# fp32 source-side table in place of a three-way bf16 split, and per-pair loading of edge lists, weights and one-hot selectors

A Trainium2 kernel in Tile, reviewed for correctness before it was run.

## The reference

~~~python
import numpy as np
import jax
import jax.numpy as jnp
def _softmax(x, axis=-1):
    return jax.nn.softmax(x, axis=axis)
def _gelu(x):
    return jax.nn.gelu(x, approximate=True)
def _silu(x):
    return jax.nn.silu(x)
def _sigmoid(x):
    return jax.nn.sigmoid(x)
def _layernorm(x, axis=-1, eps=1e-05):
    m = jnp.mean(x, axis=axis, keepdims=True)
    v = jnp.var(x, axis=axis, keepdims=True)
    return (x - m) / jnp.sqrt(v + eps)
def _scatter_add(tgt, idx, src, axis=0):
    return tgt.at[idx].add(src)
def _segment_sum(src, seg, n):
    return jax.ops.segment_sum(src, seg, n)
kernel_name = 'mk_gnn_preln_d1_gnn_r8_98e71b'
def setup_inputs(seed: int=0):
    np.random.seed(seed)
    _w = jnp.asarray
    def _rec_inputs():
        import jax
        import jax.numpy as jnp
        _gk = jax.random.key(seed)
        x = -0.0005121 + 1.001 * jax.random.normal(jax.random.fold_in(_gk, 1), (12500, 64), jnp.float32)
        _s = jax.random.randint(jax.random.fold_in(_gk, 2), (100000,), 0, 12500, jnp.int32)
        _d = jax.random.randint(jax.random.fold_in(_gk, 3), (100000,), 0, 12500, jnp.int32)
        _loop = jnp.arange(12500, dtype=jnp.int32)
        src = jnp.concatenate([_s, _d, _loop])
        dst = jnp.concatenate([_d, _s, _loop])
        _o = jnp.argsort(dst, stable=True)
        src = src[_o]
        dst = dst[_o]
        edge_weight1 = jax.random.uniform(jax.random.fold_in(_gk, 12), (212500, 1), jnp.float32, 0.0, 0.999999)
        return (x, src, dst, edge_weight1)
    x, src, dst, edge_weight1 = _rec_inputs()
    def _L0_gnn_setup():
        import jax, jax.numpy as jnp
        import numpy as np
        N_NODES = 6250
        N_EDGES = 100000
        NODE_NF = 64
        HIDDEN_NF = 128
        def _linear_params(key, fan_in, fan_out):
            kw, kb = jax.random.split(key)
            bound = 1.0 / np.sqrt(fan_in)
            W = jax.random.uniform(kw, (fan_in, fan_out), minval=-bound, maxval=bound, dtype=jnp.float32)
            b = jax.random.uniform(kb, (fan_out,), minval=-bound, maxval=bound, dtype=jnp.float32)
            return (W, b)
        key = jax.random.key(seed)
        ks = jax.random.split(key, 8)
        h = jax.random.normal(ks[0], (N_NODES, NODE_NF), dtype=jnp.float32)
        row = jax.random.randint(ks[1], (N_EDGES,), 0, N_NODES)
        col = jax.random.randint(ks[2], (N_EDGES,), 0, N_NODES)
        dist = jax.random.uniform(ks[3], (N_EDGES, 1), dtype=jnp.float32)
        eW1, eb1 = _linear_params(ks[4], 2 * NODE_NF + 1, HIDDEN_NF)
        eW2, eb2 = _linear_params(ks[5], HIDDEN_NF, HIDDEN_NF)
        nW1, nb1 = _linear_params(ks[6], HIDDEN_NF + NODE_NF, HIDDEN_NF)
        nW2, nb2 = _linear_params(ks[7], HIDDEN_NF, NODE_NF)
        return {'h': h, 'row': row, 'col': col, 'dist': dist, 'eW1': eW1, 'eb1': eb1, 'eW2': eW2, 'eb2': eb2, 'nW1': nW1, 'nb1': nb1, 'nW2': nW2, 'nb2': nb2}
    _L0_gnn_all = _L0_gnn_setup()
    _L0_gnn_in = {k: v for k, v in _L0_gnn_all.items() if k in ('eW1', 'eb1', 'eW2', 'eb2', 'nW1', 'nb1', 'nW2', 'nb2')}
    del _L0_gnn_all
    return {'x': x, 'src': src, 'dst': dst, 'edge_weight1': edge_weight1, 'L0_gnn_eW1': _L0_gnn_in['eW1'], 'L0_gnn_eb1': _L0_gnn_in['eb1'], 'L0_gnn_eW2': _L0_gnn_in['eW2'], 'L0_gnn_eb2': _L0_gnn_in['eb2'], 'L0_gnn_nW1': _L0_gnn_in['nW1'], 'L0_gnn_nb1': _L0_gnn_in['nb1'], 'L0_gnn_nW2': _L0_gnn_in['nW2'], 'L0_gnn_nb2': _L0_gnn_in['nb2']}
def reference(x, src, dst, edge_weight1, L0_gnn_eW1, L0_gnn_eb1, L0_gnn_eW2, L0_gnn_eb2, L0_gnn_nW1, L0_gnn_nb1, L0_gnn_nW2, L0_gnn_nb2):
    import jax
    import jax.numpy as jnp
    def _L0_gnn_ref(h, row, col, dist, eW1, eb1, eW2, eb2, nW1, nb1, nW2, nb2):
        import jax, jax.numpy as jnp
        import numpy as np
        N_NODES = 6250
        N_EDGES = 100000
        NODE_NF = 64
        HIDDEN_NF = 128
        def _linear_params(key, fan_in, fan_out):
            kw, kb = jax.random.split(key)
            bound = 1.0 / np.sqrt(fan_in)
            W = jax.random.uniform(kw, (fan_in, fan_out), minval=-bound, maxval=bound, dtype=jnp.float32)
            b = jax.random.uniform(kb, (fan_out,), minval=-bound, maxval=bound, dtype=jnp.float32)
            return (W, b)
        edge_in = jnp.concatenate([h[row], h[col], dist], axis=1)
        e = jax.nn.silu(edge_in @ eW1 + eb1)
        e = jax.nn.silu(e @ eW2 + eb2)
        agg = jax.ops.segment_sum(e, row, num_segments=h.shape[0])
        node_in = jnp.concatenate([h, agg], axis=1)
        out = jax.nn.silu(node_in @ nW1 + nb1) @ nW2 + nb2
        return out
    h = jnp.maximum(_layernorm(x, axis=-1), 0.0)
    x = x + _L0_gnn_ref(h, src, dst, edge_weight1, L0_gnn_eW1, L0_gnn_eb1, L0_gnn_eW2, L0_gnn_eb2, L0_gnn_nW1, L0_gnn_nb1, L0_gnn_nW2, L0_gnn_nb2)
    return x
_drawn_inputs = setup_inputs
def setup_inputs(seed=0):
    import zlib
    import numpy as np
    out = dict(_drawn_inputs(seed))
    spreads = {}
    factors = {'edge_weight1': 43.543, 'L0_gnn_eb1': 2.706, 'L0_gnn_nb1': 4.602}
    for name, (base, spread) in spreads.items():
        noise = np.random.default_rng([zlib.crc32(name.encode()), seed]).standard_normal(out[name].shape)
        drawn = base * np.exp(spread * noise) if base else spread * noise
        out[name] = jnp.asarray(drawn.astype(out[name].dtype))
    for name, factor in factors.items():
        out[name] = (out[name] * factor).astype(out[name].dtype)
    return out
~~~

## The kernel before

This version passed the check below.

Parts that the change does not touch are left out, as marked.

~~~python
import itertools
from contextlib import ExitStack
import concourse.bass as bass
import concourse.tile as tile
from concourse import mybir
from concourse._compat import with_exitstack
from concourse.masks import make_identity
F32 = mybir.dt.float32
F16 = mybir.dt.float16
BF16 = mybir.dt.bfloat16
I32 = mybir.dt.int32
AF = mybir.ActivationFunctionType
OP = mybir.AluOpType
AX = mybir.AxisListType
PSUM = bass.MemoryType.PSUM
DRAM = bass.MemoryType.DRAM
P = 128
L = 125
WL = 48
HB = 64
BLK = 1024
HALF = BLK // 2
TB = BLK // P
PAIR = 2 * BLK
G = 4
W = 144
EPS = 1e-5
LEVELS = [(1, 18, 0), (1, 32, 0), (2, 58, 32), (2, 79, 96), (2, 101, 96), (2, 123, 96), (2, 145, 96), (2, 166, 128)]
LEVELS += [(1, 188, 0), (1, 199, 0), (2, 208, 192)]
ENDS = [P * sum(n for n, _, _ in LEVELS[: w + 1]) for w in range(len(LEVELS))]
SURE = [end - spare for end, (_, _, spare) in zip(ENDS, LEVELS)]
ROWS = ENDS[-1]
CAP = ROWS // P
MID = ROWS // 2
FIRST = 4
ZP, ZB = 96, 5
FILL0, FILL_EACH, FILL_LATE = 22, 2, 8
AFTER = mybir.DependencyInfo(mybir.DependencyClass.Sync, mybir.DependencyReason.DATA)
def rows_of(ap, parts):
    return bass.AP(tensor=ap.tensor, offset=ap.offset, ap=[[0, parts], [1, ap.shape[-1]]])
@with_exitstack
def tile_gnn(ctx: ExitStack, tc: tile.TileContext, x, src, dst, ew, eW1, eb1, eW2, eb2, nW1, nb1, nW2, nb2, out):
    nc = tc.nc
    N, D = x.shape
    H = eW2.shape[0]
    E = src.shape[0]
    assert D == 64 and H == P and N % L == 0
    NB = N // L
    assert NB % G == 0 and NB <= P
    NP = -(-E // PAIR)
    LAST = E - (NP - 1) * PAIR
    PAD = PAIR - LAST
    assert LEVELS[-1][1] == -(-E // BLK) and PAD < BLK
    const = ctx.enter_context(tc.tile_pool(name="const", bufs=1))
    dram = ctx.enter_context(tc.tile_pool(name="dram", bufs=1, space=DRAM))
    q = dram.tile([(NB * CAP + 1) * P, W], F32, name="q")
    zeros = const.tile([ZP, P * G * W // ZP], F32, name="zeros")
# ... lines 58 to 67 left out
    def fill(w, B, r):
# ... lines 69 to 73 left out
        filled[w].append(i.name)
    def rows16(dma, to, of):
        for part in (slice(0, 112), slice(112, L)):
            dma(to[part], of[part])
    CH = 12
    NE, EARLY = 16, 30
    x_rows = x.rearrange("(l b) d -> l b d", b=NB)
    ident = const.tile([P, P], F32, name="ident")
    make_identity(nc, ident)
    identb = const.tile([P, P], BF16, name="identb")
    nc.vector.tensor_copy(identb, ident)
    part_i = const.tile([P, 1], I32, name="part_i")
    nc.gpsimd.iota(part_i, pattern=[[0, 1]], base=0, channel_multiplier=1)
    part = const.tile([P, 1], F32, name="part")
    nc.vector.tensor_copy(part, part_i)
    part1 = const.tile([P, 1], F32, name="part1")
    nc.vector.tensor_scalar(part1, part, 1.0, None, op0=OP.add)
    nodes_i = const.tile([P, L], I32, name="nodes_i")
    nc.gpsimd.iota(nodes_i, pattern=[[1, L]], base=1, channel_multiplier=0)
    nodes1 = const.tile([P, L], F32, name="nodes1")
    nc.vector.tensor_copy(nodes1, nodes_i)
    w1 = const.tile([P, 2, H], F32, name="w1")
    w1n = const.tile([P, H], F32, name="w1n")
# ... lines 97 to 100 left out
    eb1b = const.tile([P, H], F32, name="eb1b")
    nc.gpsimd.dma_start(eb1b, rows_of(eb1, P))
    w1d = const.tile([P, H], F32, name="w1d")
    nc.gpsimd.dma_start(w1d, rows_of(eW1[2 * D : 2 * D + 1, :], P))
    w2 = const.tile([P, H], F32, name="w2")
    nc.gpsimd.dma_start(w2, eW2)
    w1g = const.tile([P, H], F32, name="w1g")
    nc.gpsimd.dma_start(w1g, nW1[D:, :])
    w2n = const.tile([P, D], F32, name="w2n")
    nc.gpsimd.dma_start(w2n, nW2)
    nb1c = const.tile([P, 1], F32, name="nb1c")
    nc.gpsimd.dma_start(nb1c, bass.AP(tensor=nb1.tensor, offset=nb1.offset, ap=[[1, P], [1, 1]]))
    b2r = const.tile([1, G, H], F32, name="b2r")
    for t in range(G):
        nc.gpsimd.dma_start(b2r[:, t, :], rows_of(eb2, 1))
    eb2r = b2r[:, 0, :]
    nb2b = const.tile([P, D], F32, name="nb2b")
    nc.gpsimd.dma_start(nb2b, rows_of(nb2, P))
    same = const.tile([P, 1], F32, name="same")
    plus = const.tile([P, 1], F32, name="plus")
    nc.vector.tensor_scalar(plus, part, HB - 0.5, None, op0=OP.is_gt)
    nc.vector.scalar_tensor_tensor(same, plus, -float(HB), part, op0=OP.mult, op1=OP.add)
    nc.vector.tensor_scalar(plus, same, float(WL + 1), None, op0=OP.is_equal)
    nc.vector.scalar_tensor_tensor(same, plus, -1e6, same, op0=OP.mult, op1=OP.add)
    ones = const.tile([1, P], F32, name="ones")
    nc.vector.memset(ones, 1.0)
    fours = const.tile([P, 1], F16, name="fours")
    nc.vector.memset(fours, float(G))
    bad = const.tile([P, 2], F32, name="bad")
    nc.vector.memset(bad, 0.0)
    ta = dram.tile([P * NB, 3 * H], BF16, name="ta")
    tb = dram.tile([P * NB, H], F32, name="tb")
    dests = dram.tile([NP, 2, BLK], BF16, name="dests")
    bucks = dram.tile([NP, 2, BLK], BF16, name="bucks")
    tb0 = dram.tile([P * NE, H], F32, name="tb0")
    ta_buckets, tb_buckets = (t.rearrange("(l b) f -> l b f", b=NB) for t in (ta, tb))
    def product(s, hr, ps, tag, to):
        abs_ = []
        for a in range(2):
            half = slice(a * D, (a + 1) * D)
            ab = ps.tile([P, G // 2, H], F32, name="ab", tag=tag)
            for i in range(G // 2):
                nc.tensor.matmul(ab[:, i], hr[half, i, :], w1[half, s, :], start=True, stop=True)
            abs_.append(ab)
        for a in range(2):
            nc.scalar.copy(to.rearrange("l (i a) h -> l a i h", a=2)[:, a], abs_[a])
    hd = dram.tile([P, NB // 2, P], F32, name="hd")
    bkE = const.tile([P, 2 * TB, NP], F32, name="bkE")
    locE = const.tile([P, 2 * TB, NP], F32, name="locE")
    base_i = const.tile([1, 4, NP], I32, name="base_i")
    NW = 4
    wins = [const.tile([P, 2, H], F32, name=f"win{i}") for i in range(NW)]
    for win in wins:
        nc.vector.memset(win, 0.0)
        for a in range(2):
            for i, row in enumerate((w1d, eb1b)):
                at = a * HB + WL + i
                nc.gpsimd.dma_start(win[at : at + 1, a, :], row[:1, :])
    out_rows = out.rearrange("(l b) d -> l b d", b=NB)
    def nodes_in(B, sb):
        b = B * G
        xr = sb.tile([L, G, D], F32, name="xr")
        rows16(nc.sync.dma_start, xr, x_rows[:, b : b + G, :])
        nc.gpsimd.tensor_tensor(xr, xr, nb2b[:L, None, :].to_broadcast([L, G, D]), op=OP.add)
        hr = sb.tile([P, G // 2, P], F32, name="hrn")
        nc.sync.dma_start(hr, hd[:, b // 2 : b // 2 + G // 2, :])
        return xr, hr
    def nodes(B, xr, hr, ps, sb, tag):
        b = B * G
        zs = sb.tile([P, 2, G // 2, L], F32, name="zs")
        z = [ps.tile([P, G // 2, L], F32, name="z", tag=tag) for _ in range(2)]
        for a in range(2):
            nc.tensor.matmul(z[a], w1g, aggT[:, b + a : b + G : 2, :], start=True, stop=False)
        for a in range(2):
            half = slice(a * D, (a + 1) * D)
            nc.tensor.matmul(z[a], w1n[half, :], hr[half, :, :L], start=False, stop=True)
        for a in range(2):
            nc.scalar.activation(zs[:, a], z[a], AF.Silu, bias=nb1c)
        yield
        o = ps.tile([L, G, D], F32, name="o", tag=tag)
        for t in range(G):
            nc.tensor.matmul(o[:, t, :], zs[:, t % 2, t // 2, :], w2n, start=True, stop=True)
        yield
        os_ = sb.tile([L, G, D], F32, name="os")
        nc.vector.tensor_tensor(os_, o, xr, op=OP.add)
        yield
        rows16(nc.sync.dma_start, out_rows[:, b : b + G, :], os_)
    NQ = 4
    ld = ctx.enter_context(tc.tile_pool(name="ld", bufs=4))
    wk = ctx.enter_context(tc.tile_pool(name="wk", bufs=2))
    cnt = ctx.enter_context(tc.tile_pool(name="cnt", bufs=1))
    qsp = ctx.enter_context(tc.tile_pool(name="qs", bufs=8))
    top = ctx.enter_context(tc.tile_pool(name="to", bufs=4))
    with ExitStack() as work:
        mm = work.enter_context(tc.tile_pool(name="mm", bufs=4, space=PSUM))
        p2p = work.enter_context(tc.tile_pool(name="p2", bufs=2, space=PSUM))
        sgp = work.enter_context(tc.tile_pool(name="sg", bufs=1, space=PSUM))
        work.enter_context(
            tc.manual_schedule(
                engines={mybir.EngineType.PE, mybir.EngineType.DVE, mybir.EngineType.Activation, mybir.EngineType.SP}
            )
        )
        CUT = -(-BLK // 3)
        misc = sgp.tile([P, CUT + TB + 1], F32, name="misc")
        run, rank, nil = misc[:NB, :CUT], misc[:, CUT : CUT + TB], misc[:NB, CUT + TB :]
        nc.vector.memset(nil, 0.0)
        oh = cnt.tile([NB, BLK], F16, name="oh")
        carry = []
        blk = {}
        nblocks = -(-E // BLK)
        needed = [min(w for w, (_, end, _) in enumerate(LEVELS) if s < end) for s in range(nblocks)]
        def load_rows(s):
            if s < nblocks:
                p, g = s // 2, s % 2
                r, r2 = dests[p, g], bucks[p, g]
                bc = ld.tile([P, HALF], BF16, name="bc")
                of = bass.AP(tensor=r.tensor, offset=r.offset, ap=[[HALF, 2], [0, HB], [1, HALF]])
                nc.sync.dma_start(bc, of)
                bb = ld.tile([P, BLK], BF16, name="bb")
                nc.sync.dma_start(bb[:112], bass.AP(tensor=r2.tensor, offset=r2.offset, ap=[[0, 112], [1, BLK]]))
                blk[s] = [bc, bb]
        def load(s):
            if s < nblocks:
                p, g = s // 2, s % 2
                win = wins[s % NW]
                table, end = (tb0, NE * P) if s < EARLY else (tb, N)
                assert s < EARLY or len(done_b) == NB // G
                for a in range(2):
                    h = 2 * g + a
                    at = nc.sync.value_load(base_i[:, h, p : p + 1], min_val=0, max_val=end - WL)
                    nc.sync.dma_start(win[a * HB : a * HB + WL, a, :], table[bass.ds(at, WL), :])
                pick = ld.tile([P, HALF], F32, name="pick")
                blk[s] += [win, pick]
            load_rows(s + 1)
        def weights(s):
            if s < nblocks:
                pick = blk[s][3]
                e0 = s * BLK
                if e0 + BLK <= E:
                    of = bass.AP(tensor=ew.tensor, offset=ew.offset + e0, ap=[[HALF, 2], [1, HALF]])
                    nc.sync.dma_start(pick[WL::HB, :], of)
                else:
                    for a in range(2):
                        m = min(HALF, E - e0 - a * HALF)
                        if m > 0:
                            of = bass.AP(tensor=ew.tensor, offset=ew.offset + e0 + a * HALF, ap=[[m, 1], [1, m]])
                            nc.sync.dma_start(pick[a * HB + WL : a * HB + WL + 1, :m], of)
        def count(s):
            if s >= nblocks:
                return
            bc, bb, win, pick = blk[s]
            nc.vector.tensor_scalar(pick, bc, same, plus, op0=OP.is_equal, op1=OP.add)
            nc.vector.tensor_scalar(oh, bb[:NB, :], part[:NB, :], None, op0=OP.is_equal)
            yield
            weights(s)
            own = wk.tile([NB, BLK], F16, name="own")
            blk[s].append(own)
            n = min(BLK, E - s * BLK)
            full = -(-n // P) * P
            for at in range(0, full, CUT):
                m = min(CUT, full - at)
                cols = slice(at, at + m)
                nc.vector.tensor_tensor_scan(
                    run[:, :m], oh[:, cols], nil.to_broadcast([NB, m]), carry[-1] if carry else -1.0 - MID, op0=OP.add, op1=OP.add
                )
                last = min(m, n - at)
                end = run[:, last - 1 : last]
                carry[:] = [end]
                nc.vector.tensor_tensor(own[:, cols], run[:, :m], oh[:, cols], op=OP.mult)
                if at == 0:
                    yield
            limits = [(SURE[w], OP.is_gt) for w in ready_at if s + 1 == ready_at[w]]
            closed = s + 1 == nblocks or needed[s + 1] != needed[s]
            if closed:
                limits.append((SURE[needed[s]], OP.is_lt))
            if s + 1 == nblocks:
                limits.append((ROWS, OP.is_gt))
            u = wk.tile([NB, 1], F32, name="u") if limits else None
            for limit, op in limits:
                nc.vector.tensor_scalar(u, end, float(limit - 1 - MID), None, op0=op)
                nc.vector.tensor_tensor(bad[:NB, 1:2], bad[:NB, 1:2], u, op=OP.add)
            if closed and LEVELS[needed[s]][2]:
                nxt = wk.tile([NB, 1], F32, name="nxt")
# ... lines 284 to 286 left out
        def send(s):
# ... lines 288 to 296 left out
            qps = [mm.tile([P, 2, 2, H], F32, name="qp", tag="mm") for _ in range(2)]
# ... lines 298 to 302 left out
            for i, qp in enumerate(qps):
                qs = qsp.tile([P, 2, 2, W], F32, name="qs")
# ... lines 305 to 311 left out
            for i, same, qs in parts:
                if i == 0:
                    to = top.tile([P, TB], I32, name="to")
# ... lines 315 to 321 left out
                for a in range(2):
                    for t in range(2 * i, 2 * i + 2):
# ... lines 324 to 335 left out
                        for w in filled:
                            if s < ready_at[w]:
                                tc.declare_no_dep(ins, group=f"fills{w}", reason="ranks before the empty slots")
                            for zeroed in filled[w] if s >= ready_at[w] else []:
                                tc.add_manual_dep(ins, zeroed, AFTER)
# ... lines 341 to 345 left out
        def send_all(s0, s1):
            for s in range(s0, s1):
                load(s + 2)
                i, rest = divmod(s - FILL0, FILL_EACH)
                if rest == 0 and 0 <= i < len(fills):
                    fill(*fills[i])
                for j, _ in enumerate(itertools.zip_longest(count(s + 1), send(s))):
# ... lines 353 to 356 left out
        PIECES = 1 + TB // G
        pending = [needed.count(w) for w in range(len(LEVELS))]
        batch, st = {}, {}
        most = max(n for _, _, n in batches)
        def fetch(i):
            if i >= len(batches):
                return
            c, B, n = batches[i]
            assert not any(pending[: c + 1])
            while B not in done_a:
                next(feed)
            at = B * G * ROWS + G * (ENDS[c] - n * P)
            qt = ld2.tile([P, G * most, W], F32, name="qt")
            ins = nc.sync.dma_start(
                qt[:, : G * n, :].rearrange("p j w -> p (j w)"),
                q[at : at + G * n * P, :].rearrange("(p j) w -> p (j w)", p=P),
            ).ins
            for later in range(c + 1, len(LEVELS)):
                tc.declare_no_dep(ins, group=f"rows{later}", reason="these ranks were full before")
            tc.add_manual_dep(ins, last_rows[LEVELS[c][1] - 1].name, AFTER)
            tc.add_to_no_dep_group("loads", ins)
            a3 = ld2.tile([P, G, 3, H], BF16, name="a3")
            nc.sync.dma_start(
                a3.rearrange("l b s f -> l b (s f)"), ta_buckets[:, B * G : B * G + G]
            )
            batch[c, B] = [qt, a3, None]
            if c == len(LEVELS) - 1:
                node_in[B] = nodes_in(B, ndp[0])
        def of(k):
            c, B, n, g = steps[k]
            return batch[c, B], [((g * G + t) % n * G + (g * G + t) // n, (g * G + t) // n) for t in range(G)]
        def s_lr(k):
            (qt, _, _), tiles = of(k)
            loc = qt.rearrange("p j w -> p (j w)").bitcast(BF16)
            lr = mm.tile([P, G, P], F32, name="lr", tag="mm")
            for t, (j, _) in enumerate(tiles):
                at = 2 * (j * W + H) + 1
                nc.tensor.matmul(lr[:L, t, :], loc[:, at : at + 1].to_broadcast([P, L]), identb, start=True, stop=True)
            st[k] = {"lr": lr}
        def s_one_t(k):
            oneT = wk.tile([L, G, P], BF16, name="oneT")
            nc.vector.tensor_scalar(oneT, st[k].pop("lr")[:L], part1[:L, :], None, op0=OP.is_equal)
            st[k]["oneT"] = oneT
        def s_pt(k):
            (qt, a3, _), tiles = of(k)
            oneT = st[k].pop("oneT")
            pt = mm.tile([P, G, P], F32, name="pt", tag="mm")
            for t, (j, _) in enumerate(tiles):
                nc.tensor.matmul(
                    pt[:, t, :], qt[:, j, :H], ident, is_transpose=True, start=t == 0, stop=False, skip_group_check=True
                )
            for b, same in itertools.groupby(range(G), lambda t: tiles[t][1]):
                same = list(same)
                cols = slice(same[0], same[-1] + 1)
                for i in range(3):
                    nc.tensor.matmul(
                        pt[:, cols, :], a3[:L, b, i, :], oneT[:, cols, :], start=False, stop=i == 2, skip_group_check=True
                    )
            e1 = wk.tile([P, G, P], F32, name="e1")
            nc.scalar.activation(e1, pt, AF.Silu)
            st[k]["e1"] = e1
        def s_one(k):
            (qt, _, _), tiles = of(k)
            c, B, n, g = steps[k]
            wide = [P, G // n, n, L]
            loc = qt[:, : G * n, H : H + 1].rearrange("p (j b) w -> p b j w", b=G)
            one = wk.tile([P, G, L], F32, name="one")
            nc.vector.tensor_tensor(
                one.rearrange("p (b j) l -> p b j l", j=n),
                nodes1[:, None, None, :].to_broadcast(wide),
                loc[:, tiles[0][1] : tiles[0][1] + G // n].to_broadcast(wide),
                op=OP.is_equal,
            )
            st[k]["one"] = one
            if g == n - 1:
                fetch(c * (NB // G) + B + NQ)
        def s_bias(k):
            p2 = p2p.tile([P, G, H], F32, name="p2")
            nc.scalar.copy(p2, b2f)
            st[k]["p2"] = p2
        def s_p2(k):
            e1, p2 = st[k].pop("e1"), st[k].pop("p2")
            for t in range(G):
                nc.tensor.matmul(
                    p2[:, t, :], e1[:, t, :], w2, start=False, stop=t == G - 1, skip_group_check=True
                )
            e2 = wk.tile([P, G, H], F32, name="e2")
            nc.scalar.activation(e2, p2, AF.Silu)
            st[k]["e2"] = e2
        def s_seg(k):
            c, B, n, g = steps[k]
            item, tiles = of(k)
            if g == 0:
                item[2] = sgp.tile([P, G, L], F32, name="seg")
# ... lines 451 to 470 left out
        def norm(xs, n):
            xs = xs[:, :n, :]
            wide = [P, n, D]
            mean = fp.tile([P, NE], F32, name="mean")[:, :n]
            nc.vector.tensor_reduce(mean, xs, AX.X, OP.add)
            nc.vector.tensor_scalar(mean, mean, 1.0 / D, None, op0=OP.mult)
            cen = fp1.tile([P, NE, D], F32, name="cen")[:, :n]
# ... lines 478 to 480 left out
            var = fp.tile([P, NE], F32, name="var")[:, :n]
# ... lines 482 to 488 left out
        def turned(xs, g):
            ht = mm.tile([P, G // 2, P], F32, name="ht", tag="mm")
            for i in range(G // 2):
                nc.tensor.transpose(
                    ht[:, i, :], xs[:, g + 2 * i : g + 2 * i + 2, :].rearrange("p j d -> p (j d)"), ident
                )
            hr = fp.tile([P, G // 2, P], F32, name="hr")
            nc.scalar.copy(hr, ht)
            return hr
        def first_rows(g):
            hr = turned(x0, g)
            yield
            got = fp.tile([P, G, H], F32, name="got")
            product(1, hr, mm, "mm", got)
            yield
            nc.scalar.dma_start(tb0.rearrange("(p j) f -> p j f", j=NE)[:, g : g + G, :], got)
            yield
        def loaded(b0, n, xs):
            for part_ in (slice(0, 112), slice(112, L)):
                nc.sync.dma_start(xs[part_, :n, :], x_rows[part_, b0 : b0 + n, :])
            yield
        def normed(b0, n, xs):
# ... lines 511 to 513 left out
        def products(b0, g, xs):
# ... lines 515 to 518 left out
            rows_a = fp.tile([P, G, H], F32, name="rows_a")
            product(0, hr, mm, "mm", rows_a)
            nc.sync.dma_start(hd[:, b // 2 : (b + G) // 2, :], hr)
            yield
            got = fp.tile([P, G, H], F32, name="got")
            product(1, hr, mm, "mm", got)
            parts = fp.tile([P, G, 3, H], BF16, name="parts")
            nc.scalar.copy(parts[:, :, 0, :], rows_a)
            yield
            nc.vector.tensor_tensor(rows_a, rows_a, parts[:, :, 0, :], op=OP.subtract)
            nc.sync.dma_start(tb_buckets[:, b : b + G, :], got)
            done_b.append(b // G)
            yield
            nc.scalar.copy(parts[:, :, 1, :], rows_a)
            yield
            nc.vector.tensor_tensor(parts[:, :, 2, :], rows_a, parts[:, :, 1, :], op=OP.subtract)
            yield
            nc.sync.dma_start(ta_buckets[:, b : b + G, :], parts.rearrange("p b s f -> p b (s f)"))
            done_a.append(b // G)
            yield
        def turns(todo, width):
            todo, doing = [x if type(x) is tuple else (None, x) for x in todo], []
            while todo or doing:
                if todo and len(doing) < width and (todo[0][0] is None or todo[0][0] in ready):
                    doing.append(todo.pop(0)[1])
                for d in list(doing):
                    if next(d, 0) == 0:
                        doing.remove(d)
                    else:
                        yield
        def destinations():
            nc.scalar.copy(f, dstR)
            lim = lp.tile([NP, 1], F32, name="lim")
            nc.vector.tensor_scalar(lim, part[:NP], EARLY / 2 - 0.5, float(N - NE * P), op0=OP.is_gt, op1=OP.mult)
            nc.vector.tensor_scalar(lim, lim, float(NE * P - WL), None, op0=OP.add)
            yield
            nc.vector.tensor_scalar(lo, fv[:, :, 0], lim, None, op0=OP.min)
            for g in range(2):
                nc.vector.tensor_tensor(
                    rowsS[:, g, 0, :].rearrange("p (a e) -> p a e", a=2),
                    fv[:, 2 * g : 2 * g + 2, :],
                    lo[:, 2 * g : 2 * g + 2, None].to_broadcast([NP, 2, HALF]),
                    op=OP.subtract,
                )
            nc.sync.dma_start(dests, rowsS[:, :, 0, :])
            yield
            lot = mm.tile([1, 4, NP], F32, name="lot", tag="mm")
            for g in range(4):
                nc.tensor.transpose(lot[:, g, :], lo[:, g : g + 1], ident[:NP, :NP])
            nc.scalar.copy(base_i, lot)
            yield
        def sources():
            nc.scalar.copy(sf, srcR)
            yield
            nc.vector.tensor_scalar(t, sf, 0.5 - NB / 2, 1.0 / NB, op0=OP.add, op1=OP.mult)
            nc.vector.tensor_scalar(t, t, float(3 * 2**22), None, op0=OP.add)
            nc.vector.tensor_scalar(t, t, -float(3 * 2**22), None, op0=OP.add)
            nc.vector.scalar_tensor_tensor(sf, t, -float(NB), sf, op0=OP.mult, op1=OP.add)
            yield
            nc.scalar.copy(rowsS[:, :, 1, :], sf.rearrange("p (g e) -> p g e", g=2))
            nc.sync.dma_start(bucks, rowsS[:, :, 1, :])
            yield
        def by_edges(of, to):
            for k0 in range(0, 2 * TB, 4):
                tr = mm.tile([P, 4, NP], F32, name="tr", tag="mm")
                for k in range(4):
                    nc.tensor.transpose(tr[:, k, :], of[:, (k0 + k) * P : (k0 + k + 1) * P], ident[:NP, :NP])
                nc.scalar.add(to[:, k0 : k0 + 4, :], tr, 1.0 if to is locE else float(G * MID))
                yield
        def scale(p0, p1):
            v = bkE[:, :, p0:p1]
            q4 = lp.tile([P, 2 * TB, p1 - p0], F32, name="q4", tag=f"q4{p0}")
# ... lines 591 to 596 left out
        def checks():
            ends = lp.tile([NP, 2, 4], F32, name="ends")
            for i, (op, sign, limit) in enumerate(((OP.max, 1.0, WL - 0.5), (OP.min, -1.0, 0.5))):
                nc.vector.tensor_reduce(ends[:, i, :], fv, AX.X, op)
                nc.vector.tensor_tensor(ends[:, i, :], ends[:, i, :], lo, op=OP.subtract)
                nc.vector.tensor_scalar(ends[:, i, :], ends[:, i, :], sign, limit, op0=OP.mult, op1=OP.is_gt)
                yield
            nc.vector.tensor_reduce(bad[:NP, 0:1], ends.rearrange("p i g -> p (i g)"), AX.X, OP.max)
            yield from scale(FIRST, NP)
            yield
        def groups():
            starts = list(range(0, NB, CH))
            size = lambda b0: min(CH, NB - b0)
            of = [(b0, size(b0), xss[i % len(xss)]) for i, b0 in enumerate(starts)]
            todo = [loaded(*of[0]), loaded(*of[1]), normed(*of[0])]
            for i, b0 in enumerate(starts):
                if i + 2 < len(starts):
                    todo.append((b0, loaded(*of[i + 2])))
                todo += [(b0, products(b0, g, of[i][2])) for g in range(0, size(b0), G)]
                if i + 1 < len(starts):
                    todo.insert(len(todo) - size(b0) // G + 1, normed(*of[i + 1]))
            return todo
        done_a, done_b, ready, scaled = [], [], set(), set()
        feeding = ExitStack()
        fp = feeding.enter_context(tc.tile_pool(name="fp", bufs=3, side="right"))
        fp1 = feeding.enter_context(tc.tile_pool(name="fp1", bufs=1, side="right"))
        xss = [fp1.tile([P, CH, D], F32, name=f"xs{i}") for i in range(3)]
        for xs in xss:
            nc.gpsimd.memset(xs, 0.0)
        with tc.tile_pool(name="lists", bufs=1, side="right") as lp:
            x0 = lp.tile([P, NE, D], F32, name="x0")
            nc.sync.dma_start(x0, x[: NE * P, :].rearrange("(p j) d -> p j d", j=NE))
            srcR = lp.tile([NP, PAIR], I32, name="srcR")
            dstR = lp.tile([NP, PAIR], I32, name="dstR")
            f, sf, t = (lp.tile([NP, PAIR], F32, name=n) for n in ("f", "sf", "t"))
            fv = f.rearrange("p (g e) -> p g e", e=HALF)
            lo = lp.tile([NP, 4], F32, name="lo")
            rowsS = lp.tile([NP, 2, 2, BLK], BF16, name="rowsS")
            nc.vector.memset(srcR[96:NP, LAST:], N)
            vec = lambda v, lo_, n, m: bass.AP(tensor=v.tensor, offset=v.offset + lo_, ap=[[m, n], [1, m]])
            for to, v, queue in ((dstR, dst, nc.scalar), (srcR, src, nc.sync)):
                for p0, p1 in ((0, 96), (96, NP - 1)):
                    queue.dma_start(to[p0:p1, :], vec(v, p0 * PAIR, p1 - p0, PAIR))
                queue.dma_start(to[NP - 1 : NP, :LAST], vec(v, (NP - 1) * PAIR, 1, LAST))
            nc.scalar.dma_start(dstR[NP - 1 : NP, LAST:], vec(dst, E - PAD, 1, PAD))
            steps_ = [norm(x0, NE), destinations(), sources()]
            for _ in turns(steps_, 3):
# ... lines 644 to 648 left out
            counting = count(0)
            for i, _ in enumerate(turns([by_edges(sf, bkE)] + [first_rows(g) for g in range(0, NE, G)], 3)):
                if i == 8:
                    list(scale(0, FIRST))
# ... lines 653 to 662 left out
        aggp = ctx.enter_context(tc.tile_pool(name="aggp", bufs=1))
        aggT = aggp.tile([P, NB, L], F32, name="aggT")
        b2f = aggp.tile([P, G, H], F32, name="b2f")
        for _ in range(2):
            p2 = p2p.tile([P, G, H], F32, name="p2")
            nc.tensor.matmul(p2, ones, b2r, start=True, stop=True)
            nc.scalar.copy(b2f, p2)
        ld2 = work.enter_context(tc.tile_pool(name="ld2", bufs=NQ))
        ndp = []
        pieces = send_all(2 * FIRST, nblocks)
        LEAD = 3 * PIECES
# ... lines 674 to 688 left out
        for k in range(first, len(steps) + 2):
            for s in turn:
                if s is None:
# ... lines 692 to 700 left out
                    for _ in range(2):
                        if not ndp and next(feed, 0) == 0:
                            feeding.close()
                            for name, bufs in (("nd_in", NQ + 2), ("nd", 2)):
                                ndp.append(work.enter_context(tc.tile_pool(name=name, bufs=bufs, side="right")))
# ... lines 706 to 714 left out
    flag_i = const.tile([1, 1], I32, name="flag_i")
    with tc.tile_pool(name="fl", bufs=1) as fl, tc.tile_pool(name="flp", bufs=1, space=PSUM) as flp:
        fp = flp.tile([1, P], F32, name="fp")
        s = fl.tile([P, 1], F32, name="s")
        nc.vector.tensor_tensor(s, bad[:, 0:1], bad[:, 1:2], op=OP.add)
        nc.tensor.transpose(fp, s, ident)
        m = fl.tile([1, 1], F32, name="m")
# ... lines 722 to 724 left out
    with tc.If(flag > 0):
        general_sums(tc, N, E, NB, H, src, dst, ew, ta, tb, aggT, w1d, eb1b, w2, ident, ones, eb2r, part)
        with tc.tile_pool(name="fin", bufs=2) as fin, tc.tile_pool(name="fps", bufs=4, space=PSUM) as fps:
# ... lines 728 to 730 left out
def general_sums(tc, N, E, NB, H, src, dst, ew, ta, tb, aggT, w1d, eb1b, w2, ident, ones, eb2r, part):
    nc = tc.nc
    NR = -(-(N + P) // P)
    ET = E // P
    with ExitStack() as ctx:
        gd = ctx.enter_context(tc.tile_pool(name="gd", bufs=1, space=DRAM))
        gc = ctx.enter_context(tc.tile_pool(name="gc", bufs=1))
        gw = ctx.enter_context(tc.tile_pool(name="gw", bufs=1))
        gp = ctx.enter_context(tc.tile_pool(name="gp", bufs=1, space=PSUM))
        sums = gd.tile([NR * P, H], F32, name="sums")
        zero = gc.tile([P, H], F32, name="zero")
        nc.vector.memset(zero, 0.0)
        nc.sync.dma_start(
            sums.rearrange("(p r) d -> p r d", r=NR), zero[:, None, :].to_broadcast([P, NR, H])
        )
        diff = gc.tile([P, P], I32, name="diff")
        nc.gpsimd.iota(diff, pattern=[[1, P]], base=0, channel_multiplier=-1)
        before = gc.tile([P, P], F32, name="before")
        nc.vector.tensor_scalar(before, diff, 0.0, None, op0=OP.is_lt)
        spare = gc.tile([P, 1], F32, name="spare")
        nc.vector.tensor_scalar(spare, part, float(N), None, op0=OP.add)
        def tile_of(at, n):
            col = lambda v: v[bass.ds(at, n)].rearrange("(p o) -> p o", o=1)
            si = gw.tile([P, 1], I32, name="si")
            nc.sync.dma_start(si[:n], col(src))
            di = gw.tile([P, 1], I32, name="di")
            nc.sync.dma_start(di[:n], col(dst))
            w = gw.tile([P, 1], F32, name="w")
            nc.sync.dma_start(w[:n], ew[bass.ds(at, n), :])
            pre = gw.tile([P, H], F32, name="gpre")
            nc.vector.tensor_scalar(pre[:n], w1d[:n], w[:n], None, op0=OP.mult)
            nc.vector.tensor_tensor(pre[:n], pre[:n], eb1b[:n], op=OP.add)
            for k, (idx, table) in enumerate(((si, ta[:]), (di, tb[:]))):
                got = gw.tile([P, H], F32, name="got1") if k else gw.tile([P, 3, H], BF16, name="got0")
                nc.gpsimd.indirect_dma_start(
                    out=got[:n] if k else got[:n].rearrange("p s f -> p (s f)"),
                    out_offset=None,
                    in_=table,
                    in_offset=bass.IndirectOffsetOnAxis(ap=idx[:n, :], axis=0),
                )
                if k:
                    nc.vector.tensor_tensor(pre[:n], pre[:n], got[:n], op=OP.add)
                    continue
                v = gw.tile([P, H], F32, name=f"v{k}")
                nc.vector.tensor_tensor(v[:n], got[:n, 0], got[:n, 1], op=OP.add)
                nc.vector.tensor_tensor(v[:n], v[:n], got[:n, 2], op=OP.add)
                nc.vector.tensor_tensor(pre[:n], pre[:n], v[:n], op=OP.add)
            sf = gw.tile([P, 1], F32, name="gsf")
            nc.vector.tensor_copy(sf[:n], si[:n])
            srow = gp.tile([P, P], F32, name="srow")
            nc.tensor.transpose(srow[:n, :n], sf[:n].to_broadcast([n, n]), ident[:n, :n])
            same = gw.tile([P, P], F32, name="same")
            nc.vector.tensor_tensor(same[:n, :n], srow[:n, :n], sf[:n].to_broadcast([n, n]), op=OP.is_equal)
            scr = gw.tile([P, P], F32, name="scr")
            nc.vector.tensor_tensor(scr[:n, :n], same[:n, :n], before[:n, :n], op=OP.mult)
            off = gw.tile([P, 1], F32, name="off")
            nc.vector.tensor_reduce(off[:n], scr[:n, :n], AX.X, OP.max)
            to = gw.tile([P, 1], F32, name="gto")
            nc.vector.tensor_tensor(to[:n], spare[:n], sf[:n], op=OP.subtract)
            nc.vector.tensor_tensor(to[:n], to[:n], off[:n], op=OP.mult)
            ti = gw.tile([P, 1], I32, name="gti")
            nc.vector.tensor_tensor(ti[:n], to[:n], sf[:n], op=OP.add)
            pt = gp.tile([P, P], F32, name="gpt")
            nc.tensor.transpose(pt[:, :n], pre[:n], ident[:n, :n])
            e1 = gw.tile([P, P], F32, name="ge1")
            nc.scalar.activation(e1[:, :n], pt[:, :n], AF.Silu)
            p2 = gp.tile([P, H], F32, name="gp2")
            nc.tensor.matmul(p2[:n], ones[:, :n], eb2r, start=True, stop=False)
            nc.tensor.matmul(p2[:n], e1[:, :n], w2, start=False, stop=True)
            e2 = gw.tile([P, H], F32, name="ge2")
            nc.scalar.activation(e2[:n], p2[:n], AF.Silu)
            ps = gp.tile([P, H], F32, name="gps")
            nc.tensor.matmul(ps[:n], same[:n, :n], e2[:n], start=True, stop=True)
            add = gw.tile([P, H], F32, name="gadd")
            nc.scalar.copy(add[:n], ps[:n])
            nc.gpsimd.indirect_dma_start(
                out=sums[:],
                out_offset=bass.IndirectOffsetOnAxis(ap=ti[:n, :], axis=0),
                in_=add[:n],
                in_offset=None,
# ... lines 811 to 816 left out
        for b in range(NB):
            sb = gw.tile([L, H], F32, name="sb")
            nc.sync.dma_start(sb, sums[: NB * L, :].rearrange("(l b) d -> l b d", b=NB)[:, b, :])
            tp = gp.tile([P, L], F32, name="tp")
            nc.tensor.transpose(tp, sb, ident[:L, :L])
            nc.scalar.copy(aggT[:, b, :], tp)
_INS = [
# ... lines 824 to 826 left out
_OUTS = [((12500, 64), "float32")]
def kernel(**inputs):
# ... lines 829 to 835 left out
    for name in _INS:
        a = _np.ascontiguousarray(inputs[name])
        arrays[f"in_{name}_dram"] = a
        args.append(nc.dram_tensor(f"in_{name}_dram", a.shape, _mybir.dt.from_np(a.dtype), kind="ExternalInput").ap())
    for i, (shape, dtype) in enumerate(_OUTS):
        dt = _mybir.dt.from_np(_np.dtype(dtype))
        args.append(nc.dram_tensor(f"out_{i}_dram", shape, dt, kind="ExternalOutput").ap())
# ... lines 843 to 847 left out
~~~

## The change

The source-side product table `ta` is kept as plain fp32, so the three bf16 pieces, their splitting copies and the three accumulating matmuls in `s_pt` become one fp32 matmul against an fp32 one-hot. Local destinations, bucket numbers, selectors and edge weights are handled two blocks at a time: one DMA or Vector instruction serves a pair, and the `ld` pool holds two pair-sized slots instead of four block-sized ones. The first pair keeps the per-block path, and the incomplete last pair keeps it for selectors and edge weights. `dests` is laid out as pair, half, block, element so that a pair's rows are one contiguous run per half.

~~~diff
--- before.py
+++ after.py
@@ -127,11 +127,11 @@
     fours = const.tile([P, 1], F16, name="fours")
     nc.vector.memset(fours, float(G))
     bad = const.tile([P, 2], F32, name="bad")
     nc.vector.memset(bad, 0.0)
-    ta = dram.tile([P * NB, 3 * H], BF16, name="ta")
+    ta = dram.tile([P * NB, H], F32, name="ta")
     tb = dram.tile([P * NB, H], F32, name="tb")
-    dests = dram.tile([NP, 2, BLK], BF16, name="dests")
+    dests = dram.tile([NP, 2, 2, HALF], BF16, name="dests")
     bucks = dram.tile([NP, 2, BLK], BF16, name="bucks")
     tb0 = dram.tile([P * NE, H], F32, name="tb0")
     ta_buckets, tb_buckets = (t.rearrange("(l b) f -> l b f", b=NB) for t in (ta, tb))
     def product(s, hr, ps, tag, to):
@@ -185,9 +185,9 @@
         nc.vector.tensor_tensor(os_, o, xr, op=OP.add)
         yield
         rows16(nc.sync.dma_start, out_rows[:, b : b + G, :], os_)
     NQ = 4
-    ld = ctx.enter_context(tc.tile_pool(name="ld", bufs=4))
+    ld = ctx.enter_context(tc.tile_pool(name="ld", bufs=2))
     wk = ctx.enter_context(tc.tile_pool(name="wk", bufs=2))
     cnt = ctx.enter_context(tc.tile_pool(name="cnt", bufs=1))
     qsp = ctx.enter_context(tc.tile_pool(name="qs", bufs=8))
     top = ctx.enter_context(tc.tile_pool(name="to", bufs=4))
@@ -205,21 +205,27 @@
         run, rank, nil = misc[:NB, :CUT], misc[:, CUT : CUT + TB], misc[:NB, CUT + TB :]
         nc.vector.memset(nil, 0.0)
         oh = cnt.tile([NB, BLK], F16, name="oh")
         carry = []
-        blk = {}
+        blk, lists = {}, {}
         nblocks = -(-E // BLK)
         needed = [min(w for w, (_, end, _) in enumerate(LEVELS) if s < end) for s in range(nblocks)]
         def load_rows(s):
             if s < nblocks:
                 p, g = s // 2, s % 2
-                r, r2 = dests[p, g], bucks[p, g]
-                bc = ld.tile([P, HALF], BF16, name="bc")
-                of = bass.AP(tensor=r.tensor, offset=r.offset, ap=[[HALF, 2], [0, HB], [1, HALF]])
-                nc.sync.dma_start(bc, of)
-                bb = ld.tile([P, BLK], BF16, name="bb")
-                nc.sync.dma_start(bb[:112], bass.AP(tensor=r2.tensor, offset=r2.offset, ap=[[0, 112], [1, BLK]]))
-                blk[s] = [bc, bb]
+                if g == 0:
+                    bc = ld.tile([P, 2, HALF], BF16, name="bc")
+                    bb = ld.tile([P, 2, BLK], BF16, name="bb")
+                    lists[p] = [bc, bb, None]
+                bc, bb, _ = lists[p]
+                if g == 0 or p == 0:
+                    m = 1 if p == 0 else 2
+                    r, r2 = dests[p, 0, g], bucks[p, g]
+                    of = bass.AP(tensor=r.tensor, offset=r.offset, ap=[[BLK, 2], [0, HB], [1, m * HALF]])
+                    nc.sync.dma_start(bc[:, g : g + m].rearrange("p g e -> p (g e)"), of)
+                    of = bass.AP(tensor=r2.tensor, offset=r2.offset, ap=[[0, 112], [1, m * BLK]])
+                    nc.sync.dma_start(bb[:112, g : g + m].rearrange("p g e -> p (g e)"), of)
+                blk[s] = [bc[:, g], bb[:, g]]
         def load(s):
             if s < nblocks:
                 p, g = s // 2, s % 2
                 win = wins[s % NW]
@@ -228,18 +234,21 @@
                 for a in range(2):
                     h = 2 * g + a
                     at = nc.sync.value_load(base_i[:, h, p : p + 1], min_val=0, max_val=end - WL)
                     nc.sync.dma_start(win[a * HB : a * HB + WL, a, :], table[bass.ds(at, WL), :])
-                pick = ld.tile([P, HALF], F32, name="pick")
-                blk[s] += [win, pick]
+                if g == 0:
+                    lists[p][2] = ld.tile([P, 2, HALF], F32, name="pick")
+                blk[s] += [win, lists[p][2][:, g]]
             load_rows(s + 1)
         def weights(s):
             if s < nblocks:
-                pick = blk[s][3]
+                p, g = s // 2, s % 2
+                pick = lists[p][2][:, g]
                 e0 = s * BLK
-                if e0 + BLK <= E:
-                    of = bass.AP(tensor=ew.tensor, offset=ew.offset + e0, ap=[[HALF, 2], [1, HALF]])
-                    nc.sync.dma_start(pick[WL::HB, :], of)
+                m = 1 if p == 0 or e0 + 2 * BLK > E else 2
+                if m == 2 or e0 + BLK <= E:
+                    of = bass.AP(tensor=ew.tensor, offset=ew.offset + e0, ap=[[HALF, 2], [BLK, m], [1, HALF]])
+                    nc.sync.dma_start(lists[p][2][WL::HB, g : g + m, :], of)
                 else:
                     for a in range(2):
                         m = min(HALF, E - e0 - a * HALF)
                         if m > 0:
@@ -248,12 +257,19 @@
         def count(s):
             if s >= nblocks:
                 return
             bc, bb, win, pick = blk[s]
-            nc.vector.tensor_scalar(pick, bc, same, plus, op0=OP.is_equal, op1=OP.add)
+            p, g = s // 2, s % 2
+            whole = p > 0 and (2 * p + 2) * BLK <= E
+            if not whole:
+                nc.vector.tensor_scalar(pick, bc, same, plus, op0=OP.is_equal, op1=OP.add)
+            elif g == 0:
+                two, _, picks = lists[p]
+                nc.vector.tensor_scalar(picks, two, same, plus, op0=OP.is_equal, op1=OP.add)
             nc.vector.tensor_scalar(oh, bb[:NB, :], part[:NB, :], None, op0=OP.is_equal)
             yield
-            weights(s)
+            if g == 0 or not whole:
+                weights(s)
             own = wk.tile([NB, BLK], F16, name="own")
             blk[s].append(own)
             n = min(BLK, E - s * BLK)
             full = -(-n // P) * P
@@ -374,13 +390,11 @@
             for later in range(c + 1, len(LEVELS)):
                 tc.declare_no_dep(ins, group=f"rows{later}", reason="these ranks were full before")
             tc.add_manual_dep(ins, last_rows[LEVELS[c][1] - 1].name, AFTER)
             tc.add_to_no_dep_group("loads", ins)
-            a3 = ld2.tile([P, G, 3, H], BF16, name="a3")
-            nc.sync.dma_start(
-                a3.rearrange("l b s f -> l b (s f)"), ta_buckets[:, B * G : B * G + G]
-            )
-            batch[c, B] = [qt, a3, None]
+            a = ld2.tile([P, G, H], F32, name="a")
+            nc.sync.dma_start(a, ta_buckets[:, B * G : B * G + G])
+            batch[c, B] = [qt, a, None]
             if c == len(LEVELS) - 1:
                 node_in[B] = nodes_in(B, ndp[0])
         def of(k):
             c, B, n, g = steps[k]
@@ -393,13 +407,13 @@
                 at = 2 * (j * W + H) + 1
                 nc.tensor.matmul(lr[:L, t, :], loc[:, at : at + 1].to_broadcast([P, L]), identb, start=True, stop=True)
             st[k] = {"lr": lr}
         def s_one_t(k):
-            oneT = wk.tile([L, G, P], BF16, name="oneT")
+            oneT = wk.tile([L, G, P], F32, name="oneT")
             nc.vector.tensor_scalar(oneT, st[k].pop("lr")[:L], part1[:L, :], None, op0=OP.is_equal)
             st[k]["oneT"] = oneT
         def s_pt(k):
-            (qt, a3, _), tiles = of(k)
+            (qt, a, _), tiles = of(k)
             oneT = st[k].pop("oneT")
             pt = mm.tile([P, G, P], F32, name="pt", tag="mm")
             for t, (j, _) in enumerate(tiles):
                 nc.tensor.matmul(
@@ -407,12 +421,11 @@
                 )
             for b, same in itertools.groupby(range(G), lambda t: tiles[t][1]):
                 same = list(same)
                 cols = slice(same[0], same[-1] + 1)
-                for i in range(3):
-                    nc.tensor.matmul(
-                        pt[:, cols, :], a3[:L, b, i, :], oneT[:, cols, :], start=False, stop=i == 2, skip_group_check=True
-                    )
+                nc.tensor.matmul(
+                    pt[:, cols, :], a[:L, b, :], oneT[:, cols, :], start=False, stop=True, skip_group_check=True
+                )
             e1 = wk.tile([P, G, P], F32, name="e1")
             nc.scalar.activation(e1, pt, AF.Silu)
             st[k]["e1"] = e1
         def s_one(k):
@@ -519,23 +532,15 @@
             rows_a = fp.tile([P, G, H], F32, name="rows_a")
             product(0, hr, mm, "mm", rows_a)
             nc.sync.dma_start(hd[:, b // 2 : (b + G) // 2, :], hr)
             yield
+            nc.sync.dma_start(ta_buckets[:, b : b + G, :], rows_a)
+            done_a.append(b // G)
             got = fp.tile([P, G, H], F32, name="got")
             product(1, hr, mm, "mm", got)
-            parts = fp.tile([P, G, 3, H], BF16, name="parts")
-            nc.scalar.copy(parts[:, :, 0, :], rows_a)
-            yield
-            nc.vector.tensor_tensor(rows_a, rows_a, parts[:, :, 0, :], op=OP.subtract)
+            yield
             nc.sync.dma_start(tb_buckets[:, b : b + G, :], got)
             done_b.append(b // G)
-            yield
-            nc.scalar.copy(parts[:, :, 1, :], rows_a)
-            yield
-            nc.vector.tensor_tensor(parts[:, :, 2, :], rows_a, parts[:, :, 1, :], op=OP.subtract)
-            yield
-            nc.sync.dma_start(ta_buckets[:, b : b + G, :], parts.rearrange("p b s f -> p b (s f)"))
-            done_a.append(b // G)
             yield
         def turns(todo, width):
             todo, doing = [x if type(x) is tuple else (None, x) for x in todo], []
             while todo or doing:
@@ -554,14 +559,14 @@
             yield
             nc.vector.tensor_scalar(lo, fv[:, :, 0], lim, None, op0=OP.min)
             for g in range(2):
                 nc.vector.tensor_tensor(
-                    rowsS[:, g, 0, :].rearrange("p (a e) -> p a e", a=2),
+                    rowsD[:, :, g, :],
                     fv[:, 2 * g : 2 * g + 2, :],
                     lo[:, 2 * g : 2 * g + 2, None].to_broadcast([NP, 2, HALF]),
                     op=OP.subtract,
                 )
-            nc.sync.dma_start(dests, rowsS[:, :, 0, :])
+            nc.sync.dma_start(dests, rowsD)
             yield
             lot = mm.tile([1, 4, NP], F32, name="lot", tag="mm")
             for g in range(4):
                 nc.tensor.transpose(lot[:, g, :], lo[:, g : g + 1], ident[:NP, :NP])
@@ -574,10 +579,10 @@
             nc.vector.tensor_scalar(t, t, float(3 * 2**22), None, op0=OP.add)
             nc.vector.tensor_scalar(t, t, -float(3 * 2**22), None, op0=OP.add)
             nc.vector.scalar_tensor_tensor(sf, t, -float(NB), sf, op0=OP.mult, op1=OP.add)
             yield
-            nc.scalar.copy(rowsS[:, :, 1, :], sf.rearrange("p (g e) -> p g e", g=2))
-            nc.sync.dma_start(bucks, rowsS[:, :, 1, :])
+            nc.scalar.copy(rowsB, sf.rearrange("p (g e) -> p g e", g=2))
+            nc.sync.dma_start(bucks, rowsB)
             yield
         def by_edges(of, to):
             for k0 in range(0, 2 * TB, 4):
                 tr = mm.tile([P, 4, NP], F32, name="tr", tag="mm")
@@ -630,9 +635,10 @@
             dstR = lp.tile([NP, PAIR], I32, name="dstR")
             f, sf, t = (lp.tile([NP, PAIR], F32, name=n) for n in ("f", "sf", "t"))
             fv = f.rearrange("p (g e) -> p g e", e=HALF)
             lo = lp.tile([NP, 4], F32, name="lo")
-            rowsS = lp.tile([NP, 2, 2, BLK], BF16, name="rowsS")
+            rowsD = lp.tile([NP, 2, 2, HALF], BF16, name="rowsD")
+            rowsB = lp.tile([NP, 2, BLK], BF16, name="rowsB")
             nc.vector.memset(srcR[96:NP, LAST:], N)
             vec = lambda v, lo_, n, m: bass.AP(tensor=v.tensor, offset=v.offset + lo_, ap=[[m, n], [1, m]])
             for to, v, queue in ((dstR, dst, nc.scalar), (srcR, src, nc.sync)):
                 for p0, p1 in ((0, 96), (96, NP - 1)):
@@ -760,22 +766,16 @@
             pre = gw.tile([P, H], F32, name="gpre")
             nc.vector.tensor_scalar(pre[:n], w1d[:n], w[:n], None, op0=OP.mult)
             nc.vector.tensor_tensor(pre[:n], pre[:n], eb1b[:n], op=OP.add)
             for k, (idx, table) in enumerate(((si, ta[:]), (di, tb[:]))):
-                got = gw.tile([P, H], F32, name="got1") if k else gw.tile([P, 3, H], BF16, name="got0")
+                got = gw.tile([P, H], F32, name=f"got{k}")
                 nc.gpsimd.indirect_dma_start(
-                    out=got[:n] if k else got[:n].rearrange("p s f -> p (s f)"),
+                    out=got[:n],
                     out_offset=None,
                     in_=table,
                     in_offset=bass.IndirectOffsetOnAxis(ap=idx[:n, :], axis=0),
                 )
-                if k:
-                    nc.vector.tensor_tensor(pre[:n], pre[:n], got[:n], op=OP.add)
-                    continue
-                v = gw.tile([P, H], F32, name=f"v{k}")
-                nc.vector.tensor_tensor(v[:n], got[:n, 0], got[:n, 1], op=OP.add)
-                nc.vector.tensor_tensor(v[:n], v[:n], got[:n, 2], op=OP.add)
-                nc.vector.tensor_tensor(pre[:n], pre[:n], v[:n], op=OP.add)
+                nc.vector.tensor_tensor(pre[:n], pre[:n], got[:n], op=OP.add)
             sf = gw.tile([P, 1], F32, name="gsf")
             nc.vector.tensor_copy(sf[:n], si[:n])
             srow = gp.tile([P, P], F32, name="srow")
             nc.tensor.transpose(srow[:n, :n], sf[:n].to_broadcast([n, n]), ident[:n, :n])
~~~

## The check

The check is the build for the chip, then a run in the instruction-level simulator with its race detector on. The run must end, and the outputs must be finite and agree with the reference within bounds. The ways it can end:

A. it passes
B. a data race: two accesses to the same memory (SBUF, PSUM or DRAM) that nothing orders, a PSUM bank conflict among them
C. a semaphore race: a wait that different increments can meet, or an increment or clear that is not ordered with a wait and can change what the wait sees
D. deadlock or hang: instructions wait on each other for ever, whether the build finds the cycle, the simulator stops, or the run times out
E. NaN or inf turns up in an output or on the way
F. wrong values: finite, but they differ from the reference by more than the check allows
G. a read of memory that was never written or still holds another tile's data, or an access out of bounds
H. the build refuses the kernel: no space, an operand or instruction that the hardware rules do not allow, or a check of the builder such as low-precision accumulation
I. the chip stops the program with an error

## The review, before the run

**Sizes.** E = 212500 gives NP = 104, nblocks = 208 and LAST = 1556. The last pair, p = 103, is the only incomplete one.

**Layout of `dests`.** `rowsD[:, :, g, :]` receives `fv[:, 2 * g : 2 * g + 2, :]`, so the order is [p, a, g, e]. The read starts at `dests[p, 0, g]` with `[[BLK, 2], [0, HB], [1, m * HALF]]`. The half stride 2·512 equals BLK, and with m = 2 a row is g0 then g1. This matches `bc[P, 2, HALF]` and `base_i` index `2 * g + a`. `bucks` runs on contiguously. The last pair ends inside both tensors.

**Weights.** The source is `e0 + a*HALF + g*BLK + e` and the target is `lists[p][2][WL::HB, g : g + m, :]`, rows 48 and 112; the axes agree.

**Whole-pair tests.** `whole` is p > 0 and (2p+2)·1024 ≤ E. At g = 0, `weights` takes m = 2 under the same condition.
- Pair 0 uses m = 1 twice.
- For p = 103, 212992 > 212500. Block 206 therefore takes m = 1, and block 207 takes the old branch with 512 and 20 weights.
- On a whole pair the odd block neither rewrites `pick` nor calls `weights`, so the DMAed weight rows survive.

**Slots of `ld`, bufs=2 (least trusted place).** `send_all` at trip s emits `load(s + 2)`, which calls `load_rows(s + 3)`, then `count(s + 1)` beside `send(s)`.
- Pair p's `bc` and `bb` are first written at trip 2p-3. The slot's former owner, p-2, has its last visible reader, `count(2p-3)`, at trip 2p-4, which is earlier in program order.
- `pick` of pair p is first written by `count(2p)` at trip 2p-1. Its slot's old owner was last read by `send(2p-3)` at trip 2p-3.
- Two pairs live at once is exactly two slots. The manual order of PE, DVE, ACT and SP therefore meets no wait on a later release. This assumes the elided part of `send` reads only `pick`, `win` and `own`, which fits its role.

**Partial overlap.** In pair 0 and pair 103, `count` of the odd block writes `pick[:, 1]` while `send` of the even block reads `pick[:, 0]`. The bytes are disjoint. On whole pairs, the Vector write, the weight DMA and the matmul reads touch one tile in that order, so Tile adds the waits.

**`products`.** `rows_a` is no longer changed in place, so its DMA to `ta_buckets` reads a stable tile. `done_a.append` follows that DMA's emission, so `fetch` emits its read after the write and Tile orders the pair on `ta`. The shorter generator keeps start order and lowers the live tiles in `fp`. `done_b` fills sooner, so `assert s < EARLY or len(done_b) == NB // G` gets easier. Each `product` still takes and drains two `mm` banks within a step.

**`s_pt`.** Both operands are fp32: `a[:L, b, :]` is [125, 128] and `oneT[:, cols, :]` has at most 512 columns, one bank. The first transpose has `start=t == 0` and clears the bank's bits; the fp32 transposes then set them. The single `start=False` matmul accumulates, as the PSUM page of the Trainium skill describes. fp32 accumulation with start=False already runs in `s_p2`, and N = 512 in fp32 already runs in `nc.tensor.matmul(p2, ones, b2r, ...)`.

**Numerics.** A 0/1 selector times fp32 rows is at least as good as the three-piece sum. Local destinations are still small integers in bf16.

**Space per partition.** `ld` is 4·5120 = 2·10240 bytes, unchanged. `oneT` adds 2048 in total; `a` saves 4096 and the removed `parts` saves 9216. `rowsD` plus `rowsB` equals the old `rowsS`.

**Uninitialised reads.** `bb[:112]` is loaded and `[:NB]` is read. All 128 rows of `bc`, `pick` and `ta`'s source are written. Pair 0's second half is loaded before `count(1)`.

**Fallback.** `general_sums` gathers fp32 rows of H from `ta[:]` into fp32 tiles of the same width.

Chances: A 0.87, B 0.02, C 0.01, D 0.04, E 0.01, F 0.02, G 0.01, H 0.02, I 0.00.

Forecast: A.

## The result

The version passed the check. It also gave the right result on a Trainium2 chip.

## Which parts matter

Each of these was run through the same check:

- the change without its part at lines 401 to 537 (from `(qt, a3, _), tiles = of(k)`) of the kernel before: was refused by the build ("AssertionError: in_.size() = 196608, out.size() = 65536 in_.shape = (128, 4, 384), out.shape = (128, 4, 128) /   line 853, in kernel: tile_gnn(tc, *args) /   line 677, in tile_gnn: next(feed, None)")

## Why

**Table width.** `ta` became `[P * NB, H]` in F32, so writer and readers had to change together. The writer is now `nc.sync.dma_start(ta_buckets[:, b : b + G, :], rows_a)`, and the readers are the DMA into `a = ld2.tile([P, G, H], F32, name="a")` and the gather in `general_sums`. The one run with a part left out decides this point for the writer; no reader was left in the old shape with the new writer. With the old split restored in that region, the build refused with `in_.shape = (128, 4, 384), out.shape = (128, 4, 128)`. That is three pieces of 128 columns offered to one, so a forgotten writer fails at build time.

**Stability of `rows_a`.** The old code subtracted from `rows_a` in place. The new code only copies it to DRAM. `done_a.append(b // G)` comes after the DMA in code order, and `fetch` steps `feed` until `B` is in `done_a`. The read of `ta` is therefore recorded after the write, and Tile orders the two. An append in an earlier step, with a `yield` between it and the DMA, could have let the read be recorded first. Not run.

**Accumulation in `s_pt`.** The first transpose has `start=t == 0` and the one fp32 matmul has `start=False`. The PSUM page of the Trainium skill says an fp32 transpose sets the written-bits, so the matmul adds to the transposed rows. The groups cover disjoint columns. `start=True` on the matmul would overwrite the transposed rows and clear the bank's bits. Not run.

**Layout of `dests`.** `rowsD[:, :, g, :]` stores pair, half, block, element. The read strides halves by `[BLK, 2]`, which equals 2·HALF. With the old stride HALF, the second half's partitions would start at the next block's first half, giving finite wrong sums. Not run.

**Shared `pick`.** On a whole pair, one selector instruction writes both halves of all 128 rows, and then one DMA puts the weights over rows 48 and 112. The odd block must not repeat the selector, or it would erase its weights. `whole` is `p > 0 and (2 * p + 2) * BLK <= E`. At g = 0, `weights` has m = 2 exactly when p > 0 and `e0 + 2 * BLK` ≤ E, which is the same test because e0 = 2p·BLK. Pair 103 ends at 212992, past E = 212500, so it falls to the per-block path in both functions. Block 207 there loads 512 and 20 weights.

**Two slots in `ld`.** Trip s of `send_all` emits `load(s + 2)`, hence `load_rows(s + 3)`.
- Pair p's `bc` and `bb` are first written at trip 2p-3. Pair p-2 was last read by `count(2p-3)`, emitted in trip 2p-4.
- Pair p's `pick` is first written by `count(2p)` in trip 2p-1. Pair p-2's was last needed by `send(2p-3)` in trip 2p-3.

Every release therefore precedes the write that needs it in the manual order. Loading one pair further ahead would put three pairs in use on two slots. Not run.

**What is not settled.** The readers in `send` are partly left out, so the slot argument rests on their reading no more than `pick`, `win` and `own`. It is not shown whether `tc.If(flag > 0)` was taken. If a range check had raised the flag, `general_sums` would have recomputed the sums, so the passing output alone does not say which path produced it.

## On a chip

The version also gave the right result on a Trainium2 chip, which answers the question left by the simulator pass for that run. Nothing shown says how often the chip run was repeated, or whether the `general_sums` fallback was ever entered there.

## The review in hindsight

The forecast of A was right. The deciding step was counting the two `ld` slots against `load(s + 2)` and `load_rows(s + 3)`: "Two pairs live at once is exactly two slots." The second was matching the condition in `count` with the one in `weights` for pair 0 and pair 103, which closed the risk of a selector overwriting loaded weights.

The review also marked its own open point, that the elided part of `send` reads only `pick`, `win` and `own`. The runs do not contradict it.

One gap is real but small. The fallback was checked only for width and dtype ("gathers fp32 rows of H from `ta[:]`"). The review did not say that `tc.If(flag > 0)` may never run with these inputs, so a pass would not test those lines. It also did not say that a wrong bucket list could raise the flag and be hidden by the recomputation.

## What to carry to other kernels

When a DRAM table changes width or dtype, list every writer and reader, the fallback included. Here a writer left in the old shape was refused by the build. When one load or one selector comes to serve two blocks, check that the code that skips the second block and the code that loads for both test the same condition, including on the first and the partial last group. Then count live groups against `bufs` from the first write to the last read, in the order the loop emits them. When matmuls add onto a transpose in PSUM, check the element size of the transpose: the skill says an fp32 one sets the written-bits, while a 1- or 2-byte one never accumulates and did not set them in its tests.
